# A change to a kernel

A Trainium2 kernel in raw Bass. Each change is traced through the code before it is run; then its result is given, and at the end why.

## The inputs

The reference program's inputs, by name, type and shape:

~~~text
x: float32 [16, 64, 128, 128]
L0_conv_spec_w1_r: float32 [64, 64, 16, 16]
L0_conv_spec_w1_i: float32 [64, 64, 16, 16]
L0_conv_spec_w2_r: float32 [64, 64, 16, 16]
L0_conv_spec_w2_i: float32 [64, 64, 16, 16]
L0_conv_conv_w: float32 [64, 64]
L0_conv_conv_b: float32 [64]
L0_conv_k1_base: float32 [64, 64]
L0_conv_k1_spline: float32 [64, 64, 8]
L0_conv_k1_scaler: float32 [64, 64]
L0_conv_k2_base: float32 [64, 64]
L0_conv_k2_spline: float32 [64, 64, 8]
L0_conv_k2_scaler: float32 [64, 64]
~~~

## The kernel

This version passes the check below. Parts that the changes do not touch are left out, as marked.

~~~python
from contextlib import ExitStack
import numpy as np
import concourse.bass as bass
from concourse import mybir
F32 = mybir.dt.float32
ALU = mybir.AluOpType
ACT = mybir.ActivationFunctionType
AX = mybir.AxisListType
P = 128
B, C, H, W = 16, 64, 128, 128
G = 32
CG = C // G
MODES = 16
EPS = 1e-5
ORDER, GRID = 3, 5
KNOT = 2.0 / GRID
NB = GRID + ORDER
EDGE = (NB + ORDER) * KNOT / 2
KNOTS = [(k + 0.5) * KNOT for k in range(NB // 2 + 1)]
NK = len(KNOTS)
F_SILU, F_BELOW, F_CUBES, F_SQUARE, F_CUBE = 0, 1, 2, 2 + 2 * NK, 3 + 2 * NK
NF = 4 + 2 * NK
PAD = ORDER + 1
NS = MODES + 1
CH_GRP = 8
N_GRP = C // CH_GRP
SH = MODES // 2
PLACES = SH + 1
NU = 2 * 2 * PLACES
MIX_O = 16
MIX_Q = MODES // 2
KEPT = 4
PAIRS = B // 2
TN = 1024
TH = TN // W
TILES_PAIR = H * W // TN
TILES = PAIRS * TILES_PAIR
MM = 512
RING = 2
HH = TH // 2
# ... lines 41 to 47 stand in the diff
    k = np.arange(NS, dtype=np.float64)
    ky = np.arange(MODES, dtype=np.float64)
    ah = 2 * np.pi * np.outer(h, k) / H
    parts = np.stack([np.cos(ah), np.sin(ah)], 1)
    dft_h = np.concatenate([parts[:, :, i * SH:i * SH + PLACES].reshape(H, 2 * PLACES) for i in range(2)]
                           + [np.zeros((H, C - NU))], 1)
    dft_h = np.concatenate([dft_h.reshape(H // 2, 2, C)] * 2, 0)
    aw = 2 * np.pi * np.outer(w, ky) / W
    c, s = np.cos(aw), np.sin(aw)
    of_cos = np.stack([c, -s], 2).reshape(W, 2 * MODES)
    of_sin = np.stack([s, c], 2).reshape(W, 2 * MODES)
    dft_w = np.stack([np.concatenate([of_cos, of_cos], 1), np.concatenate([-of_sin, of_sin], 1)], 1)
    kx = np.concatenate([np.arange(MODES), np.arange(-MODES, 0)]).astype(np.float64)
    kx = np.concatenate([kx[:MODES].reshape(2, SH).T.ravel(), kx[MODES:].reshape(2, SH)[::-1].T.ravel()])
    ai = 2 * np.pi * np.outer(kx, h) / H
    inv_h = np.stack([np.stack([np.cos(ai), np.sin(ai)], 1), np.stack([-np.sin(ai), np.cos(ai)], 1)], 1)
    inv_h = inv_h.reshape(MODES, 2, 2, 2, H).transpose(0, 2, 1, 3, 4).reshape(4 * MODES, 2, H)
    weight = np.where(ky == 0, 1.0, 2.0)[:, None] / (H * W)
    inv_w = np.concatenate([weight * c.T, -weight * s.T], 0)
    inv_w4 = np.concatenate([inv_w] * 4, 0)
    own = np.zeros((2, 2, 2 * MODES, 2, W))
    own[:, 0, :, 0], own[:, 1, :, 1] = inv_w, inv_w
    inv_w = own.reshape(P, 2, W)
    p = np.arange(P)[:, None]
    side = 1.0 * (p % 2 == np.arange(2)[None, :])
    pick = np.concatenate([1.0 * (p // 2 // CG == np.arange(G)[None, :]), side, -side], 1)
    return {n: np.ascontiguousarray(a, dtype=np.float32) for n, a in (
        ("dft_h", dft_h), ("dft_w", dft_w), ("inv_h", inv_h), ("inv_w", inv_w), ("inv_w4", inv_w4),
        ("pick", pick), ("ident", np.eye(P)))}
def build(nc, x, w1_r, w1_i, w2_r, w2_i, conv_w, conv_b, k1_base, k1_spline, k1_scaler,
          k2_base, k2_spline, k2_scaler, dft_h, dft_w, inv_h, inv_w, inv_w4, pick, ident, out):
    modes_dram = nc.dram_tensor("modes_scratch", [MODES, 2, 2, B, 2, MIX_Q * C], F32, kind="Internal").ap()
    rows_dram = nc.dram_tensor("rows_scratch", [B, H, 2 * MODES * C], F32, kind="Internal").ap()
    pair_dram = nc.dram_tensor("pair_scratch", [P, PAIRS, P + 2], F32, kind="Internal").ap()
    with ExitStack() as keep:
        def held(name, shape):
            return keep.enter_context(nc.sbuf_tensor(name, shape, F32))
        biases = held("biases", [P, 3])
        kan_b = [biases[:, l:l + 1] for l in range(2)]
        turned_w = held("turned_w", [P, NF + 1, 2, C])
        kan_w = [turned_w[:, 0:NF, l, :] for l in range(2)]
        conv_two = turned_w[:, NF, 0, :]
        conv_bias = biases[:, 2:3]
        inv_w_sb = held("inv_w_sb", [P, 2, W])
        inv_h_sb = held("inv_h_sb", [P, 2, H])
        flat_or_spec = held("flat_or_spec", [P, MODES * C])
        first_spec_loaded = keep.enter_context(nc.semaphore("first_spec_loaded"))
        first_half(nc, locals())
        x_ring = held("x_ring", [P, RING, TN])
        rows_t = held("rows_t", [P, 2, HH, C])
        pair_t = [held(f"pair_t{p}", [P, P + 2]) for p in range(2)]
        x_loaded = keep.enter_context(nc.semaphore("x_loaded"))
        rows_loaded = keep.enter_context(nc.semaphore("rows_loaded"))
        second_half(nc, locals())
def first_half(nc, t):
    with ExitStack() as ctx:
        def sb(name, shape):
            return ctx.enter_context(nc.sbuf_tensor(name, shape, F32))
        modes = sb("modes", [P, PLACES, 2, 2 * MODES, B])
        stats = sb("stats", [P, B, G, 6])
        big = sb("big", [P, 4, C * W])
# ... lines 109 to 116 left out
def load_mix_weights(sp, t, dst, g, part, o_first, o_end):
    src = ((t["w1_r"], t["w1_i"]), (t["w2_r"], t["w2_i"]))[g][part]
    for o0 in range(o_first, o_end, MIX_O):
        for half in range(2):
            x0 = SH * (half if g == 0 else 1 - half)
            sp.dma_start(dst[half:P:2, o0:o0 + MIX_O, :, :],
                         src[:, o0:o0 + MIX_O, x0:x0 + SH, :]).then_inc(t["mix_loaded"][g][part], 16)
def place(j):
    if isinstance(j, int):
        return j // TILES_PAIR, j % TILES_PAIR, j % RING, j % 2
    return (j >> 4) & (PAIRS - 1), j & (TILES_PAIR - 1), j & (RING - 1), j & 1
# ... lines 128 to 130 left out
def load_tile(sp, t, where, own, wide):
    load_x(sp, t, where, own)
    if wide:
# ... lines 134 to 136 left out
def load_rows_wide(sp, t, where):
    pair, k, slot, par = where
    rows_in = t["rows_dram"].rearrange("(p i) (t g e) (q o) -> p i t e g q o", i=2, g=ROW_GRP, e=HG, o=C)
    wide = t["rows_t"][:].rearrange("p a h o -> p a (h o)")
    for e in range(HG):
        for i in range(2):
            at = (e * 2 + i) * C
            dst = wide[:, bass.ds(par, 1), at:at + C].rearrange("p a o -> p (a o)")
            src = rows_in[bass.ds(pair, 1), i, bass.ds(k, 1), e].rearrange("p t g q o -> (p t g) q o")
            sp.dma_start(dst, src).then_inc(t["rows_loaded"], 16)
def load_x(sp, t, where, own):
    pair, k, slot, par = where
    sp.dma_start(t["pair_t"][own][:], t["pair_dram"][:, bass.ds(pair, 1), :].rearrange("p a k -> p (a k)"))\
      .then_inc(t["x_loaded"], 16)
    x_in = t["x"].rearrange("(p i) c (t n h) w -> p t n c i (h w)", i=2, n=2, h=HH)
    for n in range(2):
        dst = t["x_ring"][n * C:(n + 1) * C, bass.ds(slot, 1), :].rearrange("c a (i m) -> c (a i) m", i=2)
        sp.dma_start(dst, x_in[bass.ds(pair, 1), bass.ds(k, 1), n].rearrange("p t c i m -> (p t c) i m"))\
          .then_inc(t["x_loaded"], 16)
def load_rows(sp, t, where):
    pair, k, slot, par = where
    rows_in = t["rows_dram"].rearrange("(p i) (t n h) (q o) -> p i t n q h o", i=2, n=2, h=HH, o=C)
    for n in range(2):
        for i in range(2):
            at = n * C + i * 2 * MODES
            dst = t["rows_t"][at:at + 2 * MODES, bass.ds(par, 1), :, :].rearrange("q a h o -> q (a h) o")
            sp.dma_start(dst, rows_in[bass.ds(pair, 1), i, bass.ds(k, 1), n].rearrange("p t q h o -> (p t q) h o"))\
              .then_inc(t["rows_loaded"], 16)
def spline_weights(nc, dve, w, worked):
# ... lines 166 to 173 left out
    for k in range(PAD):
        src, n = (diff[k - 1] if k else padded), NB + 2 * PAD - 1 - k
        link(nc.vector.tensor_tensor(diff[k], src[:, :, 1:n + 1], src[:, :, 0:n], ALU.subtract))
# ... lines 177 to 189 left out
        ins = nc.vector.tensor_tensor(both[:, q, :], right, left, ALU.add)
# ... lines 191 to 204 left out
        ins = nc.vector.scalar_tensor_tensor(out=zero, in0=d, scalar=unit * a * b * (a - 2 * EDGE), in1=zero,
                                             op0=ALU.mult, op1=ALU.add)
# ... lines 207 to 212 left out
def forward(nc, t):
    modes, stats, big = t["modes"], t["stats"], t["big"]
    with ExitStack() as ctx:
        def sb(name, shape):
            return ctx.enter_context(nc.sbuf_tensor(name, shape, F32))
        def sem(name):
            return ctx.enter_context(nc.semaphore(name))
        HALF = CH_GRP // 2
        img = big[:, 0:2, :].rearrange("p i (g t w) -> p i g t w", t=2, w=W)
        weights = big[:].rearrange("p i (o x k) -> p i o x k", x=SH, k=MODES)
        taken = [0]
        def early(*shape):
# ... lines 225 to 227 left out
            assert taken[0] <= C * W
            return part if len(shape) == 1 else part.rearrange("p (a b) -> p a b", b=shape[1])
        wide = NB + 2 * PAD
        kan = {"spline": early(C, NB), "scaler": early(C), "padded": early(C, wide), "both": early(NK, C),
               "inner": early(4, C), "sums": early(2, C), "mats": early(NF + 1, C), "bias": early(1)}
        kan["diff"] = [early(C, wide - 1 - k) for k in range(PAD)]
        late = big[:, 3, C * W // 2:C * W]
        avg, avg_sq = (late[:, k * P:(k + 1) * P] for k in range(2))
        n_bg, at = B * G, 2 * P
        mean_bg = late[:, at:at + n_bg].rearrange("p (b g) -> p b g", g=G)
        dev, dev_sq = (
            late[:, at + (1 + 2 * k) * n_bg:at + (3 + 2 * k) * n_bg].rearrange("p (e b g) -> p e b g", e=2, b=B)
            for k in range(2))
        picked = late[:, at + 5 * n_bg:at + 6 * n_bg].rearrange("p (b g) -> p b g", g=G)
        at += 6 * n_bg
        eye = late[:, at:at + P]
        dft_w_sb = late[:, at + P:at + P + 8 * MODES].rearrange("p (a b) -> p a b", a=2)
        dft_h_sb = late[:, at + 2 * P:at + 3 * P].rearrange("p (a c) -> p a c", a=2)
        root_of_one = late[:, at + 3 * P:at + 3 * P + 1]
        flat = [t["flat_or_spec"][:, i * HALF * W:(i + 1) * HALF * W].rearrange("p (f w) -> p f w", w=W) for i in range(2)]
        freq = sb("freq", [P, 2, 2 * PLACES, C, 2])
        along_h = [ctx.enter_context(nc.psum_tensor(f"along_h{i}", [P, HALF, W], F32)) for i in range(4)]
        turned = [ctx.enter_context(nc.psum_tensor(f"planes{i}", [P, HALF, P], F32)) for i in range(2)]
        along_w = ctx.enter_context(nc.psum_tensor("along_w", [P, PLACES, 2, 2 * MODES], F32))
# ... lines 252 to 266 left out
        seen_by_sp, seen_by_pe = sem("forward_seen_by_sp"), sem("forward_seen_by_pe")
        block = ctx.enter_context(nc.Block())
        def chunk(k):
            return slice(k * HALF, (k + 1) * HALF)
        @block.sync
        def _(sp):
            def load(par, b, k):
                src = t["x"][bass.ds(b, 1)].rearrange("a (g r) (h t) w -> (r h) (a g) (t w)", r=2, t=2)
                sp.dma_start(img[:, par, chunk(k), :, :].rearrange("p g t w -> p g (t w)"),
                             src[:, chunk(k), :]).then_inc(img_loaded[par][k], 16)
# ... lines 277 to 296 left out
            def next_image(b2, par):
                for k in range(N_GRP):
                    sp.wait_ge(along_h_done, N_GRP * b2 + (N_GRP // 2 * (par - 2) + k // 2 + 1))
                    sp.sem_inc(seen_by_sp, 1)
                    sp.wait_ge(stats_ready, 2 * N_GRP * b2 + (N_GRP * (par - 2) + k + 1))
                    sp.sem_inc(seen_by_sp, 1)
# ... lines 303 to 311 left out
        def _(dve):
# ... lines 313 to 319 left out
            def image(b, b2, par):
# ... lines 321 to 331 left out
            def deviations():
# ... lines 333 to 336 left out
                n_half = CG * W // 2
                nc.vector.scalar_tensor_tensor(out=dev_sq, in0=dev, scalar=float(n_half), in1=dev,
                                               op0=ALU.mult, op1=ALU.mult).then_inc(dev_ready, 1)
            def pick_own(src, dst):
                link(nc.vector.tensor_tensor(picked, src, t["pick_sb"][:, 0:G].unsqueeze(1).to_broadcast([P, B, G]),
# ... lines 342 to 344 left out
            nc.vector.memset(avg_sq, 1.0 / (CG * H * W)).then_inc(averages_set, 1)
# ... lines 346 to 349 left out
            dve.sem_inc(mats_ready, 1)
            image(0, 0, 0)
            with dve.Fori(0, B // 2 - 1) as b2:
                image(2 * b2 + 1, b2, 1)
                keep(2 * b2)
                image(2 * b2 + 2, b2 + 1, 0)
                keep(2 * b2 + 1)
            image(B - 1, B // 2 - 1, 1)
# ... lines 358 to 364 left out
        def _(pe):
            def h(b, b2, par, k):
# ... lines 367 to 369 left out
                pe.sem_inc(seen_by_pe, 1)
                for rows2 in range(2):
                    for q in range(2):
                        for r in range(2):
                            own = slice(r * C, (r + 1) * C)
                            ins = nc.tensor.matmul(along_h[2 * (k % 2) + r][q * C:(q + 1) * C, :, :],
                                                   dft_h_sb[own, rows2, :], img[own, par, chunk(2 * k + q), rows2, :],
                                                   start=(rows2 == 0), stop=(rows2 == 1), skip_group_check=True,
                                                   tile_position=(r * C, q * C))
# ... lines 379 to 385 left out
            def w(b, par):
                pe.wait_ge(freq_ready, N_GRP * b + (N_GRP + 2))
                pe.wait_ge(modes_kept, b + 1)
                for j in range(PLACES):
                    for part in range(2):
                        for n in range(2):
                            cols = slice(n * C // 2, (n + 1) * C // 2)
                            ins = nc.tensor.matmul(
                                along_w[n * C:(n + 1) * C, j, :, :].rearrange("p g m -> p (g m)"),
                                freq[:, par, part * PLACES + j, cols, :].rearrange("w c i -> w (c i)"), dft_w_sb[:, part, :],
                                start=(part == 0), stop=(part == 1), skip_group_check=True, tile_position=(0, n * C))
                ins.then_inc(along_w_done, 1)
            def image(b, b2, par, before=True):
# ... lines 399 to 425 left out
            pe.sem_inc(turned_done, 2)
            pe.sem_inc(along_w_done, 2)
            pe.sem_inc(modes_kept, 1)
            pe.wait_ge(dft_h_loaded, 16)
            image(0, 0, 0, before=False)
            pe.wait_ge(mats_ready, 1)
            pe.wait_ge(freq_ready, N_GRP + 2)
            for n, (f0, f1) in enumerate(TURNS):
                if n >= 2:
                    pe.wait_ge(weights_kept, n - 1)
                for f in range(f0, f1):
                    for d in range(2):
                        ins = nc.tensor.matmul(weights_ps[n % 2][d * C:(d + 1) * C, f - f0, :, :].rearrange("i l o -> i (l o)"),
                                               kan["mats"][:, f, :], eye, start=True, stop=True,
                                               tile_position=(0, d * C))
                ins.then_inc(weights_turned, 1)
            pe.wait_ge(weights_kept, len(TURNS))
            with pe.Fori(0, B // 2 - 1) as b2:
                image(2 * b2 + 1, b2, 1)
                image(2 * b2 + 2, b2 + 1, 0)
            image(B - 1, B // 2 - 1, 1)
# ... lines 447 to 449 left out
        def _(act):
# ... lines 451 to 454 left out
            def order(b, par, k):
                act.wait_ge(turned_done, N_GRP * b + (k + 3))
                act.wait_ge(along_w_done, b + 1)
                for half in range(2):
                    dst = freq[:, par, :, :, half].rearrange("w u (k q g r) -> w k r u q g", q=2, g=HALF, r=2)[:, k // 2, k % 2]
                    own = slice(2 * PLACES * half, 2 * PLACES * (half + 1))
                    src = turned[k % 2][:].rearrange("w g (q u) -> w u q g", q=2)[:, own]
                    ins = nc.scalar.activation(dst, src, ACT.Copy)
                ins.then_inc(freq_ready, 1)
            def image(b, par):
# ... lines 465 to 469 left out
            for l, (b_, s_, c_) in enumerate(((t["k1_base"], t["k1_spline"], t["k1_scaler"]),
                                              (t["k2_base"], t["k2_spline"], t["k2_scaler"]))):
                own = slice(l * C, (l + 1) * C)
                nc.scalar.dma_start(kan["spline"][own], s_).then_inc(natural_loaded, 16)
                nc.scalar.dma_start(kan["scaler"][own], c_).then_inc(natural_loaded, 16)
                nc.scalar.dma_start(kan["mats"][own, F_SILU, :], b_).then_inc(natural_loaded, 16)
                nc.scalar.dma_start(kan["mats"][own, NF, :], t["conv_w"]).then_inc(natural_loaded, 16)
            act.sem_inc(flat_ready, 4)
            act.sem_inc(freq_ready, 2)
            image(0, 0)
# ... lines 480 to 483 left out
            image(1, 1)
            with act.Fori(1, B // 2) as b2:
                for par in range(2):
                    image(2 * b2 + par, par)
            act.wait_ge(averages_set, 2)
            nc.scalar.activation(root_of_one, avg[:, 0:1], ACT.Sqrt)
def statistics_and_mix(nc, t):
    modes, stats, modes_dram, big = (t[n] for n in ("modes", "stats", "modes_dram", "big"))
    conv_two, conv_bias = t["conv_two"], t["conv_bias"]
    with ExitStack() as ctx:
        def sb(name, shape):
            return ctx.enter_context(nc.sbuf_tensor(name, shape, F32))
        def sem(name):
            return ctx.enter_context(nc.semaphore(name))
# ... lines 498 to 500 left out
        pair_all = sb("pair_all", [P, PAIRS, P + 2])
# ... lines 502 to 507 left out
        pair_rm = sb("pair_rm", [P, PAIRS])
        pair_mean = sb("pair_mean", [P, PAIRS])
        ps = [ctx.enter_context(nc.psum_tensor(f"mix_ps{x}", [P, MIX_Q * C], F32)) for x in range(SH)]
        ps_bias = [ps[SH - 2 + i][:, 0:PAIRS] for i in range(2)]
# ... lines 512 to 515 left out
        parts = big[:].rearrange("p i (o x k) -> p i o x k", x=SH, k=MODES)
        mix_w = [[parts[:, 2], parts[:, 3]], [parts[:, 0], parts[:, 1]]]
        NRM = MODES * 2 * 2 * B
# ... lines 519 to 545 left out
        def _(pe):
            def bias():
                pe.wait_ge(rm_ready, 1)
                for i in range(2):
                    rows = slice(i * C, (i + 1) * C)
                    ins = nc.tensor.matmul(ps_bias[i][rows, :], conv_two[rows], pair_rm[rows, :], start=True, stop=True,
                                           tile_position=(i * C, i * C))
                ins.then_inc(bias_done, 1)
            pe.sem_inc(mix_done, 2)
            for g in range(2):
                for part in range(2):
                    pe.wait_ge(t["mix_loaded"][g][part], 32 * (C // MIX_O))
                    for x in range(SH):
# ... lines 559 to 566 left out
                        for at in range(MIX_Q):
                            for col in range(2):
                                ky = col * MIX_Q + at
                                ins = nc.tensor.matmul(
                                    ps[x][col * C:(col + 1) * C, at * C:(at + 1) * C],
                                    normed[u][:, ky, :, :, :].rearrange("p f h b -> p (f h b)"), mix_w[g][part][:, :, x, ky],
                                    start=(part == 0 and at == 0), stop=(part == 1), skip_group_check=True,
                                    tile_position=(0, col * C))
# ... lines 575 to 597 left out
        def _(dve):
# ... lines 599 to 604 left out
            dve.sem_inc(var_ready, 1)
# ... lines 606 to 611 left out
            dve.sem_inc(rs_ready, 1)
            def means_of_pairs():
                dve.wait_ge(conv_loaded, 32)
                for half in range(2):
                    rows = slice(half * C, (half + 1) * C)
                    link(nc.vector.tensor_copy(pair_mean[rows, :], conv_mean_rs[rows, 0, half:B:2]))
                    link(nc.vector.tensor_tensor(pair_rm[rows, :], conv_mean_rs[rows, 1, half:B:2], pair_mean[rows, :], ALU.mult))
                dve.sem_inc(rm_ready, 1)
            def bias_of_pairs():
                dve.wait_ge(bias_done, 1)
                for i in range(2):
                    rows = slice(i * C, (i + 1) * C)
                    link(nc.vector.tensor_scalar(pair_all[rows, :, P], ps_bias[i][rows, :], -1.0, conv_bias[rows, 0:1],
                                                 ALU.mult, ALU.add))
                dve.sem_inc(bias_kept, 1)
                nc.vector.tensor_scalar(pair_all[:, :, P + 1], pair_all[:, :, P], EDGE, None, ALU.add).then_inc(pair_made, 1)
            side = t["pick_sb"][:, G:G + 4]
            for half in range(2):
                nc.vector.tensor_scalar(rs_own[:, half, :], rs_c, side[:, half:half + 1], None, ALU.mult)
                nc.vector.tensor_scalar(rs_neg[:, half, :], rs_c, side[:, 2 + half:3 + half], None, ALU.mult)
            link(nc.vector.tensor_scalar(mean_first[:], mean_c, side[:, 0:1], None, ALU.mult))
            dc = modes[:, 0, 0, 0, :]
            link(nc.vector.scalar_tensor_tensor(out=dc, in0=mean_first[:], scalar=-float(H * W), in1=dc,
                                                op0=ALU.mult, op1=ALU.add))
            def norm(g, pass_, x2, u):
# ... lines 637 to 640 left out
                for f, (part, scale) in enumerate(takes):
                    ins = nc.vector.tensor_tensor(
                        normed[u][:, :, f, :, :], here[:, :, part:part + 1, :].to_broadcast([P, MODES, 2, B]),
                        scale[:].unsqueeze(1).to_broadcast([P, MODES, 2, B]), ALU.mult)
# ... lines 645 to 659 left out
def second_half(nc, t):
    x, out, kan_w, kan_b, inv_w_sb, pair_t = (
        t[n] for n in ("x", "out", "kan_w", "kan_b", "inv_w_sb", "pair_t"))
    x_ring, rows, x_loaded, rows_loaded = (t[n] for n in ("x_ring", "rows_t", "x_loaded", "rows_loaded"))
    modes_dram, rows_dram = t["modes_dram"], t["rows_dram"]
    with ExitStack() as ctx:
        def sb(name, shape):
            return ctx.enter_context(nc.sbuf_tensor(name, shape, F32))
        def ps(name):
            return ctx.enter_context(nc.psum_tensor(name, [P, TN], F32))
        def sem(name):
            return ctx.enter_context(nc.semaphore(name))
        above = [sb(f"above{l}", [P, TN]) for l in range(2)]
        below = [sb(f"below{l}", [P, TN]) for l in range(2)]
        S = [sb(f"S{l}", [P, TN]) for l in range(2)]
        size = [sb(f"size{l}", [P, TN]) for l in range(2)]
        square = [sb(f"square{l}", [P, TN]) for l in range(2)]
        bowl = [sb(f"bowl{l}", [P, TN]) for l in range(2)]
        offset = [[sb(f"offset{l}{q}", [P, TN]) for q in range(NK)] for l in range(2)]
        cube = [[sb(f"cube{q}{side}", [P, TN]) for side in "rl"] for q in range(NK)]
        inner_cube = sb("inner_cube", [P, TN])
        act_out = sb("act_out", [P, TN])
        last_x = sb("last_x", [P, TN])
        l1_shift = sb("l1_shift", [P, 1])
        silu_of_bias = sb("silu_of_bias", [P, 1])
        y_banks = ctx.enter_context(nc.psum_tensor("y_banks", [P, ROW_GRP * MM], F32))
        y_ps, inv_ps = y_banks[:, 0:TN], y_banks[:, TN:2 * TN]
        l1_ps, l2_ps = ps("l1_ps"), ps("l2_ps")
        K = 4 * MODES
        BANKS = 2 * MODES * C // MM
        FIRST_ROWS = 2 * TH
        inv_h_sb = t["inv_h_sb"]
        spec = [t["flat_or_spec"], sb("spec1", [2 * K, MODES * C])]
        rows_out = [[sb(f"rows{p}{u}", [H, 2 * MODES * C]) for u in range(2)] for p in range(2)]
        first_rows_stored = sem("first_rows_stored")
        spec_loaded = [sem(f"spec_loaded{p}") for p in range(2)]
        rows_done = [sem(f"rows_done{u}") for u in range(2)]
        rows_kept = [sem(f"rows_kept{u}") for u in range(2)]
        rows_stored = [[sem(f"rows_stored{p}{u}") for u in range(2)] for p in range(2)]
        def inv_bank(n, u):
            wide = (inv_ps, l2_ps, l1_ps, y_ps, inv_ps, l2_ps, l1_ps)[n] if n < 2 * BANKS - 1 else inv_ps
            return wide[:, u * MM:(u + 1) * MM]
        def l1_of(like):
            return inv_ps if like == 1 else l1_ps
        def round_of(i, like, pos):
            n = 2 * BANKS + 2 * (i - 2) + pos if isinstance(i, int) and i >= 2 else None
            return n if n is not None and n < BANKS * PAIRS else None
        def keep_round(eng, n, u, copy):
            pair, k = n // BANKS, n % BANKS
            if k == 0 and pair >= 2:
                eng.wait_ge(rows_stored[pair % 2][u], 16 * (pair // 2))
            eng.wait_ge(rows_done[u], n + 1)
            copy(rows_out[pair % 2][u][:, k * MM:(k + 1) * MM], inv_bank(n, u)).then_inc(rows_kept[u], 1)
        inv_w4_sb = sb("inv_w4_sb", [P, W])
        inv_w4_loaded = sem("inv_w4_loaded")
        def buf(layer, like):
            return 1 if layer == 1 or like == 0 else 0
# ... lines 717 to 723 stand in the diff
        shift_ready = sem("shift_ready")
        y_done = sem("y_done")
        above_ready = [sem("above0_ready"), sem("above1_ready")]
        below_ready = [sem("below0_ready"), sem("below1_ready")]
        S_ready = [sem("S0_ready"), sem("S1_ready")]
        size_ready = [sem("size0_ready"), sem("size1_ready")]
        offset_ready = [sem("offset0_ready"), sem("offset1_ready")]
        square_ready = [sem("square0_ready"), sem("square1_ready")]
        bowl_ready = [sem("bowl0_ready"), sem("bowl1_ready")]
        cube_ready = [sem("cube0_ready"), sem("cube1_ready")]
        used = [sem("used0"), sem("used1")]
        USES = NK + 1
        gelu_ready = sem("gelu_ready")
        x_added = sem("x_added")
        last_x_loaded, last_x_added = sem("last_x_loaded"), sem("last_x_added")
        seen, seen_by_sp, seen_by_pool = sem("seen"), sem("seen_by_sp"), sem("seen_by_pool")
        first, last = -1, TILES - 1
        LOOP0, LOOP1 = 2 + 2 * PAIRS, TILES - 4
        assert (LOOP1 - LOOP0) % 2 == 0
        def steps(eng, body):
            for i in range(first, LOOP0):
                body(i, i)
            with eng.Fori(0, (LOOP1 - LOOP0) // 2) as turn:
                for u in range(2):
                    body(2 * turn + (LOOP0 + u), LOOP0 + u)
            for i in range(LOOP1, last + 1):
                body(i, i)
        def work(i, like):
            return [(0, i + 1, like + 1)] * (like < last) + [(1, i, like)] * (like >= 0)
        def following(i, like, layer):
            if layer == 0 and like >= 0:
                return 1, i, like, False
            if layer == 0:
                return 0, i + 2, like + 2, True
            if like + 2 <= last:
                return 0, i + 2, like + 2, False
            if like + 1 <= last:
                return 1, i + 1, like + 1, True
            return None
        def tile_of(ring, j):
            slot = j % RING if isinstance(j, int) else j & (RING - 1)
            return ring[:, slot, :] if isinstance(slot, int) else ring[:, bass.ds(slot, 1), :].rearrange("p a n -> p (a n)")
        block = ctx.enter_context(nc.Block())
        @block.sync
        def _(sp):
            def store(where):
                sp.dma_start(tile_in_dram(out, *where[:2]), act_out[:]).then_inc(out_stored, 16)
            def load_spec(pair):
                for u in range(2):
                    sp.dma_start(spec[pair % 2][u * K:(u + 1) * K, :],
                                 modes_dram[:, :, :, 2 * pair + u].rearrange("s r h l f -> (s r h) (l f)"))\
                      .then_inc(spec_loaded[pair % 2], 16)
            def store_rows(pair, u, h0, h1, stored):
                sp.dma_start(rows_dram[2 * pair + u, h0:h1, :], rows_out[pair % 2][u][h0:h1, :]).then_inc(stored, 16)
            load_x(sp, t, place(0), 0)
            load_spec(1)
            sp.wait_ge(x_loaded, 48)
            load_x(sp, t, place(1), 1)
            for u in range(2):
                sp.wait_ge(rows_kept[u], BANKS)
                store_rows(0, u, 0, FIRST_ROWS, first_rows_stored)
            load_spec(2)
            sp.wait_ge(first_rows_stored, 32)
            load_rows(sp, t, place(0))
            for u in range(2):
                store_rows(0, u, FIRST_ROWS, H, rows_stored[0][u])
            sp.wait_ge(rows_loaded, 64)
            load_rows(sp, t, place(1))
            for u in range(2):
                sp.wait_ge(rows_kept[u], 2 * BANKS)
            load_spec(3)
            for u in range(2):
                store_rows(1, u, 0, H, rows_stored[1][u])
            sp.dma_start(inv_w4_sb[:], t["inv_w4"]).then_inc(inv_w4_loaded, 16)
            AHEAD = 4
            for j in range(2, 2 * PAIRS + AHEAD + 1):
                if j == 2 or j % TILES_PAIR == 0:
# ... lines 801 to 807 stand in the diff
                    store(place(j - AHEAD))
                pair = (j - AHEAD + 1) // 2
                if j % 2 == 1 and 2 <= pair < PAIRS:
                    for u in range(2):
                        sp.wait_ge(rows_kept[u], BANKS * (pair + 1))
                        store_rows(pair, u, 0, H, rows_stored[pair % 2][u])
                    if pair + 2 < PAIRS:
                        load_spec(pair + 2)
            for p in range(2):
                for u in range(2):
                    sp.wait_ge(rows_stored[p][u], 16 * (PAIRS // 2))
            LOOPED = 2 * PAIRS + AHEAD + 1
# ... lines 820 to 826 stand in the diff
                sp.sem_inc(seen_by_sp, 1)
                store(stored)
            with sp.Fori(0, (TILES - 1 - LOOPED) // 2) as two:
                for u in range(2):
                    turn_over(2 * two + (LOOPED + u), (LOOPED + u) % 2)
            turn_over(TILES - 1, (TILES - 1) % 2)
            sp.dma_start(last_x[:], tile_in_dram(x, *place(TILES - 1)[:2])).then_inc(last_x_loaded, 16)
            for j in range(TILES - AHEAD, TILES - 1):
                sp.wait_ge(x_added, 16 * (j + 1))
                store(place(j))
            sp.wait_ge(last_x_added, 1)
            store(place(TILES - 1))
            sp.wait_ge(out_stored, 16 * TILES)
        @block.gpsimd
        def _(pool):
            with pool.Fori(0, TILES - 1) as j:
                pool.wait_ge(gelu_ready, j + 1)
                pool.sem_inc(seen_by_pool, 1)
                pool.dma_start(act_out[:], tile_in_dram(x, *place(j)[:2]), accum_op=ALU.add).then_inc(x_added, 16)
        @block.vector
        def _(dve):
            def cubes(layer, tile, like, q):
                dve.wait_ge(offset_ready[layer], NK * tile + (q + 1))
                before = (1, tile - 2, like - 2) if layer == 0 else (0, tile + 1, like + 1)
                if like == 1 and layer == 0:
                    before = (0, tile - 1, like - 1)
                if like == last and layer == 1:
                    before = (1, tile - 1, like - 1)
                if before[2] >= 0:
                    dve.wait_ge(used[before[0]], USES * before[1] + (q + 1))
                own = buf(layer, like)
                for side, distance in enumerate((below, above)):
                    nc.vector.scalar_tensor_tensor(out=cube[q][side][:], in0=distance[own][:],
                                                   scalar=EDGE - KNOTS[q], in1=offset[own][q][:], op0=ALU.min,
                                                   op1=ALU.mult).then_inc(cube_ready[layer], 1)
                return before
            def cube_of_x(layer, tile, like, before):
                own = buf(layer, like)
                dve.wait_ge(square_ready[layer], tile + 1)
                if before[2] >= 0:
                    dve.wait_ge(used[before[0]], USES * before[1] + USES)
                nc.vector.scalar_tensor_tensor(out=inner_cube[:], in0=below[own][:], scalar=EDGE, in1=square[own][:],
# ... lines 869 to 886 left out
        def _(act):
            def take(layer, tile, par, like):
                if layer == 0:
                    act.wait_ge(y_done, tile + 1)
                    src, shift, bias = y_src(like), pair_t[par][:, P + 1:P + 2], pair_t[par][:, P:P + 1]
                else:
                    act.wait_ge(used[0], USES * tile + USES)
                    src, shift, bias = l1_of(like)[:], l1_shift[:, 0:1], kan_b[0][:, 0:1]
                def to(a):
                    return as_groups(a, like if layer == 0 else 0)
                own = buf(layer, like)
# ... lines 898 to 900 left out
                nc.scalar.activation(to(above[own]), src, ACT.Relu, bias=shift).then_inc(above_ready[layer], 1)
                def silu():
                    if again:
                        act.wait_ge(used[layer], USES * tile - (USES - 1))
                    nc.scalar.activation(to(S[own]), src, ACT.Silu, bias=bias).then_inc(S_ready[layer], 1)
# ... lines 906 to 908 left out
            def squares(layer, tile, like, silu=None):
                own = buf(layer, like)
                again = like >= (2 if layer == 0 else 1)
                act.wait_ge(above_ready[layer], tile + 1)
                nc.scalar.activation(below[own][:], above[own][:], ACT.Relu, bias=2 * EDGE,
                                     scale=-1.0).then_inc(below_ready[layer], 1)
                act.wait_ge(below_ready[layer], tile + 1)
                nc.scalar.activation(size[own][:], below[own][:], ACT.Abs, bias=EDGE,
                                     scale=-1.0).then_inc(size_ready[layer], 1)
                act.wait_ge(size_ready[layer], tile + 1)
                for q in range(NK):
                    nc.scalar.activation(offset[own][q][:], size[own][:], ACT.Square,
                                         bias=-KNOTS[q]).then_inc(offset_ready[layer], 1)
                    if q == 0 and silu:
                        silu()
                nc.scalar.activation(square[own][:], size[own][:], ACT.Square).then_inc(square_ready[layer], 1)
                if again:
                    act.wait_ge(used[layer], USES * tile)
                nc.scalar.activation(bowl[own][:], size[own][:], ACT.Square,
                                     bias=-2 * EDGE).then_inc(bowl_ready[layer], 1)
            def gelu(j, like):
                act.wait_ge(used[1], USES * j + USES)
                if like >= 1:
                    act.wait_ge(out_stored, 16 * j)
                nc.scalar.activation(act_out[:], l2_ps[:], ACT.Gelu, bias=kan_b[1][:, 0:1]).then_inc(gelu_ready, 1)
            def copy(dst, src):
                return nc.scalar.activation(dst, src, ACT.Copy)
            def step(i, like):
                for pos, (layer, tile, like_) in enumerate(work(i, like)):
                    n = round_of(i, like, pos - 1) if pos else round_of(i - 1, like - 1, 1)
                    if n is not None:
                        keep_round(act, n, 0, copy)
                    after = following(i, like, layer)
                    if after:
                        take(after[0], after[1], after[2] % 2, after[2])
                    if layer == 0 and like >= 1:
                        gelu(i - 1, like - 1)
                    if after:
                        squares(*after[:3])
                if like == last:
                    gelu(last - 1, last - 1)
                    gelu(last, last)
            nc.scalar.activation(silu_of_bias[:], kan_b[0][:], ACT.Silu)
            for n in range(2 * BANKS):
                keep_round(act, n, 0, copy)
            act.wait_ge(shift_ready, 1)
            squares(0, 0, 0, take(0, 0, 0, 0))
            steps(act, step)
# ... lines 957 to 972 stand in the diff
                        pe.wait_ge(rows_kept[u], BANKS)
                for n in range(2):
                    for i in range(2):
                        half, image = slice(n * C, (n + 1) * C), slice(i * C, (i + 1) * C)
                        nc.tensor.matmul(y_ps[image, n * MM:(n + 1) * MM], pair_t[par][half, image],
                                         src[half, i * MM:(i + 1) * MM], start=True, stop=False, skip_group_check=True,
                                         tile_position=(n * C, i * C))
                if isinstance(j, int) and j == 0:
                    for n in range(BANKS, 2 * BANKS):
                        inverse_round(n)
                pe.wait_ge(rows_loaded, 64 * (j + 1))
                pe.sem_inc(seen, 1)
                for h in range(HH):
                    for n in range(2):
                        for i in range(2):
                            half, image = slice(n * C, (n + 1) * C), slice(i * C, (i + 1) * C)
                            at = n * MM + h * W
                            ins = nc.tensor.matmul(y_ps[image, at:at + W], rows[half, par, h, :], inv_w_sb[half, i, :],
# ... lines 991 to 997 stand in the diff
                        pe.wait_ge(rows_kept[u], BANKS * PAIRS)
                for g2 in range(2):
# ... lines 1000 to 1019 stand in the diff
                for n in range(TN // MM):
                    for r in range(2):
                        rows_, cols = slice(r * C, (r + 1) * C), slice(n * C, (n + 1) * C)
                        ins = nc.tensor.matmul(dst[cols, r * MM:(r + 1) * MM], kan_w[layer][rows_, f, :],
                                               src[rows_, n * MM:(n + 1) * MM], start=(f == 0), stop=(f == NF - 1),
                                               tile_position=(r * C, n * C))
                return ins
            def inverse_round(n):
                pair, k = n // BANKS, n % BANKS
                if n == 0:
                    pe.wait_ge(t["first_spec_loaded"], 32 * 3)
                elif k == 0:
                    pe.wait_ge(spec_loaded[pair % 2], 32 * (pair // 2 + pair % 2))
                part, cols = k // (BANKS // 2), k % (BANKS // 2) * MM
                for u in range(2):
                    if pair > 0:
                        pe.wait_ge(rows_kept[u], n - 3 if n < 2 * BANKS - 1 else n - 2 if n < 2 * BANKS else n)
                for half in range(2):
                    for u in range(2):
                        own, h = slice(u * K, (u + 1) * K), slice(half * C, (half + 1) * C)
                        ins = nc.tensor.matmul(inv_bank(n, u)[h], inv_h_sb[own, part, h], spec[pair % 2][own, cols:cols + MM],
                                               start=True, stop=True, tile_position=(u * K, half * C))
# ... lines 1042 to 1048 stand in the diff
                    pe.wait_ge(S_ready[layer], tile + 1)
                    if layer == 0 and like_ == 0:
                        for u in range(2):
                            pe.wait_ge(rows_kept[u], 2 * BANKS)
                    if layer == 0 and like_ >= 2:
                        pe.wait_ge(S_ready[1], tile if like_ > 2 else tile - 1)
                    if layer == 1 and like_ >= 1:
                        pe.wait_ge(gelu_ready, tile)
                    own = buf(layer, like_)
                    product(dst, layer, F_SILU, S[own])
                    pe.wait_ge(below_ready[layer], tile + 1)
                    product(dst, layer, F_BELOW, below[own])
                    for q in range(NK):
                        for side in range(2):
                            pe.wait_ge(cube_ready[layer], (2 * NK + 1) * tile + (2 * q + side + 1))
                            ins = product(dst, layer, F_CUBES + 2 * q + side, cube[q][side])
                        ins.then_inc(used[layer], 1)
                        n = round_of(i, like, pos)
                        if q == 1 and n is not None:
                            inverse_round(n)
                    pe.wait_ge(bowl_ready[layer], tile + 1)
                    product(dst, layer, F_SQUARE, bowl[own])
                    pe.wait_ge(cube_ready[layer], (2 * NK + 1) * tile + (2 * NK + 1))
                    product(dst, layer, F_CUBE, inner_cube).then_inc(used[layer], 1)
            for n in range(BANKS):
                inverse_round(n)
            y(0, 0, -2)
            steps(pe, step)
_INS = ["x", "spec_w1_r", "spec_w1_i", "spec_w2_r", "spec_w2_i", "conv_w", "conv_b", "k1_base", "k1_spline",
        "k1_scaler", "k2_base", "k2_spline", "k2_scaler"]
def kernel(**inputs):
    import numpy as _np
    import concourse.bacc as _bacc
    from concourse import mybir as _mybir
    from concourse.bass_utils import run_bass_kernel_spmd as _run
    nc = _bacc.Bacc("TRN2", target_bir_lowering=False, num_devices=1)
    arrays, args = {}, []
    for name in _INS:
        a = _np.ascontiguousarray(inputs[name if name == "x" else f"L0_conv_{name}"])
        arrays[f"in_{name}_dram"] = a
        args.append(nc.dram_tensor(f"in_{name}_dram", a.shape, _mybir.dt.from_np(a.dtype), kind="ExternalInput").ap())
# ... lines 1090 to 1092 left out
    out = nc.dram_tensor("out_0_dram", (B, C, H, W), _mybir.dt.float32, kind="ExternalOutput").ap()
# ... lines 1094 to 1096 left out
~~~

## The check

Each version is built for the chip and then run in the instruction-level simulator with its race detector on. The run must end, and the outputs must be finite and agree with the reference within bounds. A version can fail by a data race, a semaphore race, a deadlock, NaN or inf, wrong values, a read of memory that it has not written, or a refusal by the build. The simulator fills memory that was never written with NaN and refuses most reads of bytes that still belong to an earlier tile.

## Change 1, to the kernel above

~~~diff
--- before.py
+++ after.py
@@ -41,7 +41,7 @@
 ROW_GRP = 4
 HG = TH // ROW_GRP
 GW = HG * W
-WIDE_FROM = 2 * PAIRS + 3
+WIDE_FROM = 2 * PAIRS + 4
 def tables():
     h = np.arange(H, dtype=np.float64)
     w = np.arange(W, dtype=np.float64)
@@ -717,7 +717,8 @@
         def y_src(like):
             if like < WIDE_FROM:
                 return y_ps
-            return y_banks[:].rearrange("p (g m) -> p g m", m=MM)[:, :, 0:GW]
+            at = like % 2 * GW
+            return y_banks[:].rearrange("p (g m) -> p g m", m=MM)[:, :, at:at + GW]
         def as_groups(a, like):
             return a[:] if like < WIDE_FROM else a[:].rearrange("p (g m) -> p g m", m=GW)
         out_stored = sem("out_stored")
@@ -801,7 +802,9 @@
                     pair = j // TILES_PAIR
                     for u in range(2):
                         sp.wait_ge(rows_stored[pair % 2][u], 16 * (pair // 2 + 1))
-                sp.wait_ge(y_done, j)
+                sp.wait_ge(y_done, j - j % 2 if j >= WIDE_FROM else j)
+                if j >= WIDE_FROM:
+                    sp.wait_ge(S_ready[0], j - 1)
                 load_tile(sp, t, place(j), j % 2, j >= WIDE_FROM)
                 if j >= AHEAD:
                     sp.wait_ge(x_added, 16 * (j - (AHEAD - 1)))
@@ -820,7 +823,9 @@
             assert (TILES - 1 - LOOPED) % 2 == 0
             def turn_over(j, own):
                 loaded, stored = place(j), place(j - AHEAD)
-                sp.wait_ge(y_done, j)
+                sp.wait_ge(y_done, j - own)
+                sp.sem_inc(seen_by_sp, 1)
+                sp.wait_ge(S_ready[0], j - 1)
                 sp.sem_inc(seen_by_sp, 1)
                 load_tile(sp, t, loaded, own, True)
                 sp.wait_ge(x_added, 16 * (j - (AHEAD - 1)))
@@ -957,16 +962,15 @@
         @block.tensor
         def _(pe):
             def y(j, par, like):
-                pe.wait_ge(x_loaded, 48 * (j + 1))
+                wide = like + 2 >= WIDE_FROM
+                pe.wait_ge(x_loaded, 48 * (j + (2 if wide else 1)))
                 if not isinstance(j, int) or j > 0:
                     pe.wait_ge(S_ready[0], j)
                 pe.sem_inc(seen, 1)
-                src = tile_of(x_ring, j)
-                if like + 2 < WIDE_FROM:
-                    ins = y_by_halves(src, par, j)
+                if wide:
+                    y_of_two(j, like + 2).then_inc(y_done, 2)
                 else:
-                    ins = y_by_quarters(src, par, j, like + 2)
-                ins.then_inc(y_done, 1)
+                    y_by_halves(tile_of(x_ring, j), par, j).then_inc(y_done, 1)
             def y_by_halves(src, par, j):
                 if isinstance(j, int) and j == 0:
                     for u in range(2):
@@ -991,7 +995,7 @@
                                                    start=False, stop=(h == HH - 1), skip_group_check=True,
                                                    tile_position=(n * C, i * C))
                 return ins
-            def y_by_quarters(src, par, j, like):
+            def y_of_two(j, like):
                 if like == WIDE_FROM:
                     pe.wait_ge(inv_w4_loaded, 16)
                     for u in range(2):
@@ -1000,20 +1004,21 @@
                     for n in range(2):
                         for i in range(2):
                             half, image = slice(n * C, (n + 1) * C), slice(i * C, (i + 1) * C)
-                            at = (2 * n + g2) * MM
-                            nc.tensor.matmul(y_banks[image, at:at + GW], pair_t[par][half, image],
-                                             src[half, i * MM + g2 * GW:i * MM + (g2 + 1) * GW], start=True, stop=False,
-                                             skip_group_check=True, tile_position=(n * C, i * C))
-                pe.wait_ge(rows_loaded, 64 * (j + 1))
+                            at, from_ = (2 * n + g2) * MM, i * MM + g2 * GW
+                            nc.tensor.matmul(y_banks[image, at:at + MM].rearrange("p (t m) -> p t m", t=2),
+                                             pair_t[0][half, image], x_ring[half, :, from_:from_ + GW],
+                                             start=True, stop=False, skip_group_check=True, tile_position=(n * C, i * C))
+                pe.wait_ge(rows_loaded, 64 * (j + 2))
                 pe.sem_inc(seen, 1)
-                for e in range(HG):
-                    for g in range(ROW_GRP):
-                        q = slice(g * 2 * MODES, (g + 1) * 2 * MODES)
-                        at = g * MM + e * W
-                        ins = nc.tensor.matmul(y_banks[:, at:at + W],
-                                               rows[q, par, 2 * e:2 * e + 2, :].rearrange("q i o -> q (i o)"),
-                                               inv_w4_sb[q, :], start=False, stop=(e == HG - 1), skip_group_check=True,
-                                               tile_position=(g * 2 * MODES, 0))
+                for two in range(2):
+                    for e in range(HG):
+                        for g in range(ROW_GRP):
+                            q = slice(g * 2 * MODES, (g + 1) * 2 * MODES)
+                            at = g * MM + two * GW + e * W
+                            ins = nc.tensor.matmul(y_banks[:, at:at + W],
+                                                   rows[q, two, 2 * e:2 * e + 2, :].rearrange("q i o -> q (i o)"),
+                                                   inv_w4_sb[q, :], start=False, stop=(two == 1 and e == HG - 1),
+                                                   skip_group_check=True, tile_position=(g * 2 * MODES, 0))
                 return ins
             def product(dst, layer, f, src):
                 pe.sem_inc(seen, 1)
@@ -1042,7 +1047,7 @@
                         if half == 1:
                             ins.then_inc(rows_done[u], 1)
             def step(i, like):
-                if like + 2 <= last:
+                if like + 2 <= last and (like + 2 < WIDE_FROM or like % 2 == 0):
                     y(i + 2, like % 2, like)
                 for pos, (layer, tile, like_) in enumerate(work(i, like)):
                     dst = l1_of(like_) if layer == 0 else l2_ps
~~~

### Trace

1. Hunks in order.
 - `WIDE_FROM` goes from 19 to 20.
 - `y_src` picks columns `like % 2 * GW` in each of the four `y_banks` banks.
 - The static SP loop and `turn_over` relax the `y_done` wait for odd tiles and add a wait on `S_ready[0]`.
 - `y` waits for two tiles of `x_loaded` and increments `y_done` by 2.
 - `y_of_two` takes `pair_t[0]`, both `x_ring` slots, both `rows` slots and full banks.
 - `step` calls `y` only on even `like` from tile 20.

2. Constants: PAIRS=8, TILES=128, HH=4, HG=2, GW=256, LOOP0=18, LOOP1=124, LOOPED=21. Does every tile get exactly one `y`? `y(0,0,-2)` and `like` -1..17 give tiles 0..19 by halves. In the loop, `like`=18 gives `y_of_two` for 20,21, then 22,23 on the next turn; `like`=19 fails the new condition. The loop covers 18..123, so its last pair is 124,125. After it, `like`=124 gives 126,127, `like`=125 is skipped and 126, 127 exceed `last`. `y_done` ends at 20+54*2=128. The coverage is exact.

3. `like == WIDE_FROM` now holds inside the PE loop, because the call passes 18+2. It waits each turn for `inv_w4_loaded` 16 and `rows_kept` 32. Both are monotone totals, and neither is cleared. Inverse rounds stop at n=31 in step 13, so these pass and protect banks 2 and 3.

4. Shapes. The destination `y_banks[image, at:at + MM]` becomes [64,2,256], 512 fp32 columns, exactly one bank. The source `x_ring[half, :, from_:from_ + GW]` is [64,2,256] with slot as the middle dim. Tile j is even, so slot 0 is tile j and slot 1 is j+1, matching `like % 2 * GW` on the reader. `from_` = i*512+g2*256 picks image i and row pair g2, as before. Dim 0 alone carries partitions. Both operands are legal.

5. Does one `start=True` clear another's bits? The Trainium skill's PSUM page says the clear covers the whole bank on the quadrants written. Bank 2n+g2 receives one start on partitions 0-63 (i=0) and one on 64-127 (i=1), each covering both tiles at once. The later `start=False` matmuls land at two*256+e*128 = 0, 128, 256, 384, all inside written columns. Had each tile started separately, the first tile's bits would have been at risk, and with them its partial sum; here there is a single start.

6. Rows: `load_rows_wide` puts row e, image i at `(e * 2 + i) * C` in slot par. The read `rows[q, two, 2*e:2*e+2, :]` matches it. Tiles 20 and up all load wide (`j >= WIDE_FROM`, then `True`); tile 19 loads and computes by halves. `pair_t[0]` serves both tiles: 16 tiles per pair is even, so j and j+1 share a pair.

7. Can a count be met by the wrong DMA? Load 21 may fly with load 20, both on `x_loaded` and `rows_loaded`. The consumer waits 48*22 and 64*22, the whole total issued. Load 22 waits `y_done >= 22`, which follows both. Tile 19 waits 48*20, and load 20 waits `y_done >= 20`. No partial count is trusted.

8. Overwrites by loads. Load 21 writes slot 1, last read by y(19); `y_done >= 20` covers it. Load 23 waits 22, after the pair 20,21. For `pair_t`, ACT's `take` reads the shift and bias of tile j-2 in the same parity; `S_ready[0] >= j - 1` covers tiles through j-2. At 22 this means tile 20 taken, at 23 tile 21. The old chain through PE's wait is gone for these, and the new wait replaces it. ScalarE is strict FIFO, with `above` issued ahead of `S`.

9. PSUM: can PE write a bank that ACT still reads? y(22) writes all four banks and first waits `S_ready[0] >= 22`, so tiles 20 and 21 have both been read. y(20) waits 20, clearing the `y_ps` reads of tile 19. ACT reads tile 20 only at `y_done >= 21`, met by the jump from 20 to 22 on the last matmul. MATMULs complete in program order, so all banks are written by then.

10. Tile 21's `y_done` now arrives a step earlier on PE. Did that wait hide a guard for `above[0]`? Formerly y(21) preceded layer-0 tile 20's products, so it never guarded tile 20's buffers. `silu` waits `used[0] >= USES*21-(USES-1)`, one use of tile 20, which covers S and the below product. The guard of `above` is in left-out lines that the diff does not alter.

11. Deadlock? y(22) in PE step 20 needs loads 22 and 23. Load 22 needs `y_done` 22 (step 18) and `S_ready` 21 (ACT step 18). Then store(18) needs `x_added` for 18: gelu(18) in ACT step 19, fed by PE step 18's layer 1. Load 23 needs `S_ready` 22: take(0,21) in ACT step 19, whose uses come from PE steps 18 and 19. All precede PE step 20. gelu(18) needs store(17), which SP issues in `turn_over(21)` before load 22.

12. The end: load 126 needs `y_done` 126 and `S_ready` 125, store(122) follows gelu(122) in ACT step 123, and load 127 needs `S_ready` 126, tile 125 in ACT step 123. y(126) in PE step 124 then waits 48*128 and 64*128, the full totals. SP runs 21..126 in 53 double turns, parities 1 and 0, then 127 with own=1.

13. `.then_inc(y_done, 2)` sits on a matmul. The Trainium skill's overview says compute semaphores go by 1. The passing code has `pe.sem_inc(turned_done, 2)`, an increment of 2 on this engine but as a separate instruction, so it does not settle the engine-attached form. No printed check refuses it; this remains a residual risk. Only PE increments `y_done`, and only ACT `S_ready[0]`, so each wait has one source.

14. Weighing: no fault follows from the printed lines. The riskiest new access is load 21 or 23 issued while its partner is in flight, overwriting `pair_t[1]` and slot 1; `sp.wait_ge(S_ready[0], j - 1)` with `y_done >= j - own` closes it. The increment by 2 is the remaining doubt. The forecast is that the version passes.

Verdict before the run: it passes the check (chance of passing: 84 in 100).

### Result

The version passed the check. It also gave the right result on a Trainium2 chip.

## Why change 1 passed

A near version failed with a data race:

~~~text
RaceCondition: Single-core race (core 0)
WRITE(pair_t1) without proper synchronization with prior op READ(pair_t1) which is Activation instruction #906, but this WRITE is only synchronized with Activation instructions through #896. The current op is SDMA packets on HWDGE queue of SP (qSPDynamicHW) engines 0,1,2,3,4,5,6,7,8,9,10,11,12,13,14,15 (#376 on engine 0).
Prior Instruction I-5491 : ACT Activation wait:S[cube0_ready]>=209 out=[dt.float32@above0_set:[[1024, 128], [1, 1024]]] in=[dt.float32@y_banks_set:[[2048, 128], [1, 1024]], dt.float32@pair_t1_set+129:[[130, 128], [1, 1]], 1, 0] func=ActivationFunctionType.Relu  update:S[above0_ready]++1
[cut]
~~~

From that version to this one:

~~~diff
--- before.py
+++ after.py
@@ -804,4 +804,6 @@
                         sp.wait_ge(rows_stored[pair % 2][u], 16 * (pair // 2 + 1))
                 sp.wait_ge(y_done, j - j % 2 if j >= WIDE_FROM else j)
+                if j >= WIDE_FROM:
+                    sp.wait_ge(S_ready[0], j - 1)
                 load_tile(sp, t, place(j), j % 2, j >= WIDE_FROM)
                 if j >= AHEAD:
@@ -823,4 +825,6 @@
                 loaded, stored = place(j), place(j - AHEAD)
                 sp.wait_ge(y_done, j - own)
+                sp.sem_inc(seen_by_sp, 1)
+                sp.wait_ge(S_ready[0], j - 1)
                 sp.sem_inc(seen_by_sp, 1)
                 load_tile(sp, t, loaded, own, True)
~~~

The change lets one PE call compute two tiles, so `sp.wait_ge(y_done, j - own)` admits an odd tile's load one tile sooner. Before the change, `y_done >= j` also implied that y(j-1) had passed its own wait on `S_ready[0]`, which for that call asks for j-1, so tile j-2 had been taken. That hidden order is gone.

The near version shows the break. Its message has an SP load writing `pair_t1` against an ACT Relu that reads `pair_t1_set+129` and writes `above0_set`. The Relu's wait is `cube0_ready` >= 209 = 11*19, so it is likely the `take` of tile 19. The write is then likely load 21 in `turn_over`, with `y_done >= 20`. That wait proves y(19) done, but proves only takes through tile 18.

In this version `sp.wait_ge(S_ready[0], j - 1)` asks for 20 at load 21. The `S_ready[0]` increment sits on the Silu, issued after the Relu that reads the shift. The Trainium skill's PSUM page calls ScalarE's queue strict FIFO, so both reads of `pair_t[1]` are over. Even loads need the line too: at load 22, `y_done >= 22` proves takes only through tile 19, while tile 20 still needs `pair_t[0]`.

The deciding rule comes from the message: a DMA write must be ordered after the earlier engine read of the same bytes.

The trace in hindsight. The forecast was right. Step 8 decided it: it named the lost chain through PE's wait and the new wait that replaces it, and step 14 picked the same line for `pair_t[1]`. 

Step 10 rested on left-out lines for the guard of `above`; the message prints a wait on `cube0_ready` >= 209 on that Relu, which is likely that guard.

Step 13's doubt about `.then_inc(y_done, 2)` on a matmul is settled by both results: the build and simulator accept it, and the chip run came out right. The pass also supports the deadlock walk of steps 11 and 12.

To carry over. When a producer is batched over two tiles and a loader's wait on its count is relaxed, list every other reader whose completion the old count implied, here ACT's bias and shift reads of `pair_t`, and check that a wait, direct or through a chain, covers each.
